# A change to a kernel

A Trainium2 kernel in raw Bass. Each change is traced through the code before it is run; then its result is given, and at the end why.

## The inputs

The reference program's inputs, by name, type and shape:

~~~text
x: float32 [3125, 256]
src: int32 [53125]
dst: int32 [53125]
edge_weight: float32 [53125]
L0_gnn_W0: float32 [128, 256]
L0_gnn_b0: float32 [128]
L0_gnn_W1: float32 [128, 128]
L0_gnn_b1: float32 [128]
L0_mix_wq: float32 [256, 256]
L0_mix_wk: float32 [256, 256]
L0_mix_wv: float32 [256, 256]
L0_mix_wo: float32 [256, 256]
L0_mix_bo: float32 [256]
L0_mix_ln_k_g: float32 [64]
L0_mix_ln_k_b: float32 [64]
L0_mix_ln_v_g: float32 [64]
L0_mix_ln_v_b: float32 [64]
L0_ffn_gate_w: float32 [256, 8]
L0_ffn_gate_b: float32 [8]
L0_ffn_w1: float32 [8, 256, 1024]
L0_ffn_b1: float32 [8, 1024]
L0_ffn_w2: float32 [8, 1024, 256]
L0_ffn_b2: float32 [8, 256]
~~~

## The kernel

This version passes the check below. Parts that the changes do not touch are left out, as marked.

~~~python
from contextlib import ExitStack, contextmanager
import concourse.bass as bass
from concourse import mybir
from concourse.alu_op_type import AluOpType as ALU
F32 = mybir.dt.float32
BF16 = mybir.dt.bfloat16
F16 = mybir.dt.float16
I32 = mybir.dt.int32
ACT = mybir.ActivationFunctionType
AX_X = mybir.AxisListType.X
ds = bass.ds
N = 3125
E = 53125
D = 256
H = 128
P = 128
NT = 25
NE = 8
CAPX = 489
XS = 512
F = 1024
NH = 8
HD = 64
FMAX = 3.4028234663852886e38
LAST = N - (NT - 1) * P
NP = NT * P
NR = 25
NG = NT * NR
CAP = P
EP = 125
ET = E // EP
B5 = 5
NB = ET // B5
OHW = NG
MAGIC = float(1.5 * 2 ** 23)
CHUNK = 391
EPS = 1e-5
NWL = 18
NTR = 24
DW = 4
SLOTS = 5
def ge(eng, semaphore, value):
    if not isinstance(value, int) or value > 0:
        eng.wait_ge(semaphore, value)
def tiles(eng, step):
    for j in range(SLOTS):
        step(j, j)
    with eng.Fori(1, NT // SLOTS) as i:
        for s in range(SLOTS):
            step(i * SLOTS + s, s)
def tiles_ahead(eng, ahead, step):
    ahead(0, 0)
    for j in range(SLOTS):
        ahead(j + 1, (j + 1) % SLOTS)
        step(j, j)
    with eng.Fori(1, NT // SLOTS - 1) as i:
        for s in range(SLOTS):
            ahead(i * SLOTS + s + 1, (s + 1) % SLOTS)
            step(i * SLOTS + s, s)
    for s in range(SLOTS):
        j = NT - SLOTS + s
        if j + 1 < NT:
            ahead(j + 1, (s + 1) % SLOTS)
        step(j, s)
def straight_ahead(ahead, step):
    ahead(0, 0)
    for j in range(NT):
        if j + 1 < NT:
            ahead(j + 1, (j + 1) % SLOTS)
        step(j, j % SLOTS)
def graph_program(nc, a, out):
    ctx = ExitStack()
    with ctx:
        def sb(name, shape, dt=F32):
            return ctx.enter_context(nc.sbuf_tensor(name, shape, dt))
        def sem(name):
            return ctx.enter_context(nc.semaphore(name))
        def dram(name, shape, dt=F32):
            return nc.dram_tensor(name, shape, dt, kind="Internal").ap()
        rec_dram = dram("rec_dram", [CAP * NG, 4])
        adj_dram = dram("adj_dram", [NT, P, NP])
        xbuf_dram = dram("xbuf_dram", [NE * XS, D])
        ybuf_dram = dram("ybuf_dram", [NE * XS, D])
        X1 = sb("X1", [P, NT, D])
        XN = sb("XN", [P, NT, D])
        HT = sb("HT", [P, 2, NP])
        ADJ = sb("ADJ", [P, SLOTS, NP])
        P01 = sb("P01", [P, NT, D])
        Y = sb("Y", [P, NT, H])
# ... lines 90 to 100 left out
        yf = Y[:, :, :].rearrange("p t d -> p (t d)")
        recL = yf[:, 0:NG * 4].rearrange("p (g f) -> p g f", f=4)
        adjf = ADJ[:, :, :].rearrange("p s n -> p (s n)")
        oh = adjf[0:EP, 0:5 * 320].bitcast(BF16).rearrange("p (s n) -> p s n", s=5)
        junk = adjf[0:EP, 1600:1600 + 5 * 320].bitcast(BF16).rearrange("p (s n) -> p s n", s=5)
        zeros = adjf[:, 3200:3200 + NG * 4]
        iota_i = adjf[:, 6400:6400 + 640].bitcast(I32)
        iota_g = sb("iota_g", [P, 640], F16)
        iota_n = sb("iota_n", [P, P])
        ones_f = sb("ones_f", [P, P])
        ident = sb("ident", [P, P])
        before_f = sb("before_f", [P, P])
        before = sb("before", [P, P], BF16)
# ... lines 114 to 152 left out
        KC = adjf[:, 0:NT * 512].rearrange("p (t n) -> p t n", t=NT)
# ... lines 154 to 160 left out
        M = sb("M", [P, 2, D])
        bc = [HT[:, k, :].rearrange("p (g n) -> p g n", g=NR) for k in range(2)]
        br = [ADJ[:, 2 + k, :].rearrange("p (g n) -> p g n", g=NR) for k in range(2)]
# ... lines 164 to 166 left out
        LG = yf[:, 0:NT * NE].rearrange("p (t e) -> p t e", e=NE)
# ... lines 168 to 182 left out
        G = P01
# ... lines 184 to 195 left out
        ps = ctx.enter_context(nc.psum_tensor("ps", [P, 8, 512], F32))
# ... lines 197 to 211 left out
        s_hot = sem("s_hot")
        s_wgt = sem("s_wgt")
        s_tail = sem("s_tail")
        s_bmm = sem("s_bmm")
        s_bev = sem("s_bev")
        s_ast = [sem(f"s_ast{i}") for i in range(2)]
# ... lines 218 to 274 left out
        m_dve = sem("m_dve")
        m_carry = sem("m_carry")
        m_own = sem("m_own")
        m_copy = sem("m_copy")
# ... lines 279 to 295 left out
        def more_rounds(eng):
            count = eng.value_load(rounds[0:1, 0:1], min_val=1, max_val=E // CAP + 1)
            with eng.If(count > 1):
                with eng.Fori(1, count) as k:
                    yield k
        block = ctx.enter_context(nc.Block())
        @block.sync
        def _(sp):
            sp.dma_start(src_i, a["src"].rearrange("(p t) -> p t", t=ET)).then_inc(s_edge, 16)
            sp.dma_start(dst_i, a["dst"].rearrange("(p t) -> p t", t=ET)).then_inc(s_edge, 16)
            sp.dma_start(val, a["edge_weight"].rearrange("(p t) -> p t", t=ET)).then_inc(s_edge, 16)
            row = lambda name: a[name].rearrange("(a n) -> a n", a=1)
            half = lambda name: a[name].rearrange("(r p) n -> p r n", p=P)
            for dst, src in ((wk_n, half("L0_mix_wk")), (wv_n, half("L0_mix_wv")), (wo_n, half("L0_mix_wo")), (wq_n[:, :, :], half("L0_mix_wq")),
                             (W0_n, a["L0_gnn_W0"]), (W1_n, a["L0_gnn_W1"]), (b1_n, a["L0_ffn_b1"]), (gate_w[:, :, :], half("L0_ffn_gate_w")),
                             (bo_r, row("L0_mix_bo")), (gb1_r, row("L0_gnn_b1")), (gate_b, row("L0_ffn_gate_b")),
                             (vg_r, row("L0_mix_ln_v_g")), (vb_r, row("L0_mix_ln_v_b")),
                             (cols[:, 0:1], a["L0_gnn_b0"].rearrange("(p a) -> p a", a=1)),
                             (cols[0:HD, 1:2], a["L0_mix_ln_k_g"].rearrange("(p a) -> p a", a=1)),
                             (cols[HD:P, 1:2], a["L0_mix_ln_k_g"].rearrange("(p a) -> p a", a=1)),
                             (cols[0:HD, 2:3], a["L0_mix_ln_k_b"].rearrange("(p a) -> p a", a=1)),
                             (cols[HD:P, 2:3], a["L0_mix_ln_k_b"].rearrange("(p a) -> p a", a=1))):
                sp.dma_start(dst, src).then_inc(s_w, 16)
            sp.wait_ge(s_zero, 3)
            sp.dma_start(rec_dram.rearrange("(s g) f -> s (g f)", g=NG), zeros).then_inc(s_recz, 16)
            sp.dma_start(X1[:, 0:NT - 1, :], a["x"][0:(NT - 1) * P, :].rearrange("(j p) d -> p j d", p=P)).then_inc(s_x, 16)
            sp.wait_ge(s_const, 6)
            sp.dma_start(X1[0:LAST, NT - 1, :], a["x"][(NT - 1) * P:N, :]).then_inc(s_x, 16)
            for i in range(4):
                sp.dma_start(xbuf_dram.rearrange("(p c) d -> p (c d)", p=P)[:, i * 2048:(i + 1) * 2048], zeros[:, 0:2048]).then_inc(s_xz, 16)
            sp.wait_ge(s_scat[0], 16 * B5 * ((NB + 1) // 2))
            sp.wait_ge(s_scat[1], 16 * B5 * (NB // 2))
            sp.dma_start(recL.rearrange("p g f -> p (g f)"), rec_dram.rearrange("(s g) f -> s (g f)", g=NG)).then_inc(s_recl, 16)
            def store(j, slot):
                sp.wait_ge(s_bev, 7 * (j + 1))
                sp.dma_start(adj_dram[ds(j, 1), :, :].rearrange("a p n -> p (a n)"), ADJ[:, slot, :]).then_inc(s_ast[slot], 16)
            with sp.Fori(0, NT // 2) as i:
                store(i * 2, 0)
                store(i * 2 + 1, 1)
            store(NT - 1, 0)
            sp.wait_ge(s_ast[0], 16 * (NT // 2 + 1))
            sp.wait_ge(s_ast[1], 16 * (NT // 2))
            sp.wait_ge(s_rounds, 1)
            with more_rounds(sp) as k:
                sp.wait_ge(m_zero, k)
                sp.dma_start(rec_dram.rearrange("(s g) f -> s (g f)", g=NG), zeros).then_inc(m_clear, 16)
                sp.wait_ge(m_scat, 16 * ET)
                sp.dma_start(recL.rearrange("p g f -> p (g f)"), rec_dram.rearrange("(s g) f -> s (g f)", g=NG)).then_inc(m_recl, 16)
                with sp.Fori(0, NT) as j:
                    tile = k * NT + j - NT
                    sp.dma_start(ADJ[:, 0, :], adj_dram[ds(j, 1), :, :].rearrange("a p n -> p (a n)")).then_inc(m_load, 16)
                    sp.wait_ge(m_add, tile * NR + NR)
                    sp.dma_start(adj_dram[ds(j, 1), :, :].rearrange("a p n -> p (a n)"), ADJ[:, 0, :]).then_inc(m_store, 16)
                    sp.wait_ge(m_store, tile * 16 + 16)
                    sp.sem_inc(m_carry, 1)
            for half in range(2):
                def load(j, slot, first):
                    if not (first and half == 0):
                        sp.wait_ge(s_tile, half * NT + j - SLOTS + 1)
                    sp.dma_start(ADJ[:, slot, 0:4 * CHUNK],
                                 adj_dram[ds(j, 1), :, half * 4 * CHUNK:(half + 1) * 4 * CHUNK].rearrange("a p n -> p (a n)")).then_inc(s_ald[slot], 16)
                for j in range(SLOTS):
                    load(j, j, True)
                with sp.Fori(1, NT // SLOTS) as i:
                    for j in range(SLOTS):
                        load(i * SLOTS + j, j, False)
            for l in (0, 1):
                def load(j, slot):
                    if l == 0:
                        if isinstance(j, int):
                            sp.wait_ge(s_tile, 2 * NT - SLOTS + 1 + j)
                        else:
                            sp.wait_ge(s_zt[0], j - SLOTS + 1)
                    else:
                        if isinstance(j, int):
                            sp.wait_ge(s_zt[0], NT - SLOTS + 1 + j)
                        else:
                            sp.wait_ge(s_zt[1], j - SLOTS + 1)
                    sp.dma_start(ADJ[:, slot, 0:8 * CHUNK], adj_dram[ds(j, 1), :, 0:8 * CHUNK].rearrange("a p n -> p (a n)")).then_inc(s_ald[slot], 16)
                tiles(sp, load)
            sp.wait_ge(s_zt[1], NT)
            sp.dma_start(b2_b, a["L0_ffn_b2"].rearrange("e d -> (e d)").partition_broadcast(P)).then_inc(s_b2, 16)
            def weights(e, s):
                sp.dma_start(w1s[:, s, :, :], a["L0_ffn_w1"][ds(e, 1), :, :].rearrange("a (c p) f -> p (a c) f", p=P)).then_inc(s_wl[s], 16)
                sp.dma_start(w2s[:, s, :, :], a["L0_ffn_w2"][ds(e, 1), :, :].rearrange("a (c p) f -> p (a c) f", p=P)).then_inc(s_wl[s], 16)
            def tokens(e, s):
                sp.dma_start(xbs[:, s, :, :], xbuf_dram[ds(e * XS, XS), :].rearrange("(c p) f -> p c f", p=P)).then_inc(s_wl[s], 16)
            def ystore(e, s):
                sp.wait_ge(s_yv, 4 * (e + 1))
                sp.dma_start(ybuf_dram[ds(e * XS, XS), :].rearrange("(c p) f -> p c f", p=P), ybs[:, s, :, :]).then_inc(s_yst[s], 16)
# ... lines 386 to 397 left out
            for j in range(NT):
                sp.wait_ge(s_fin, j + 1)
                n = P if j < NT - 1 else LAST
                sp.dma_start(out[j * P:j * P + n, :], XN[0:n, j, :]).then_inc(s_out, 16)
            sp.wait_ge(s_odd, 1)
# ... lines 403 to 410 left out
        def _(gp):
# ... lines 412 to 426 left out
            def scatter(b, q):
                gp.wait_ge(s_idx, b + 1)
                gp.wait_ge(s_rec, b + 1)
                if not isinstance(b, int):
                    gp.wait_ge(s_carry, b)
                gp.tensor_tensor(dummy[:, 0:1], dummy[:, 1:2], dummy[:, 2:3], ALU.add).then_inc(s_carry, 1)
                for i in range(B5):
                    gp.indirect_dma_start(rec_dram[:, :], bass.IndirectOffsetOnAxis(ap=idx5[:, q, i:i + 1], axis=0),
                                          rec5[:, q, i, :], None, bounds_check=CAP * NG - 1, oob_is_err=False).then_inc(s_scat[q], 16)
            scatter(0, 0)
            with gp.Fori(0, NB // 2) as m:
                scatter(m * 2 + 1, 1)
                scatter(m * 2 + 2, 0)
            gp.wait_ge(s_ast[0], 16 * (NT // 2 + 1))
            gp.wait_ge(s_ast[1], 16 * (NT // 2))
            gp.wait_ge(s_rounds, 1)
            with more_rounds(gp) as k:
                gp.wait_ge(m_idx, k)
                gp.sem_inc(m_carry, 1)
                gp.memset(zeros, 0.0).then_inc(m_zero, 1)
                gp.wait_ge(m_clear, k * 16)
                gp.sem_inc(m_carry, 1)
                with gp.Fori(0, NB) as b:
                    batch = k * NB + b - NB
# ... lines 451 to 454 left out
                    for i in range(B5):
                        gp.indirect_dma_start(rec_dram[:, :], bass.IndirectOffsetOnAxis(ap=idx5[:, 0, i:i + 1], axis=0),
                                              rec5[:, 0, i, :], None, bounds_check=CAP * NG - 1, oob_is_err=False).then_inc(m_scat, 16)
                    gp.wait_ge(m_scat, b * (16 * B5) + 16 * B5)
                    gp.wait_ge(m_own, batch + 1)
                gp.wait_ge(m_recl, k * 16)
                gp.sem_inc(m_carry, 1)
                gp.inc_swdge_sem([m_scat], [16 * ET], mode="sub")
            gp.wait_ge(s_slot, 1)
            gp.wait_ge(s_xz, 64)
            for j in range(NT):
                n = P if j < NT - 1 else LAST
                gp.indirect_dma_start(xbuf_dram[:, :], bass.IndirectOffsetOnAxis(ap=sidx[0:n, j:j + 1], axis=0),
                                      XN[0:n, j, :], None, bounds_check=NE * XS - 1, oob_is_err=False).then_inc(s_disp, 16)
            for s in range(2):
                gp.wait_ge(s_yst[s], 16 * NE // 2)
            for j in range(NT):
                n = P if j < NT - 1 else LAST
                gp.indirect_dma_start(G[0:n, j, :], None, ybuf_dram[:, :],
                                      bass.IndirectOffsetOnAxis(ap=gidx[0:n, j:j + 1], axis=0)).then_inc(s_gat[j], 16)
        @block.scalar
        def _(act):
            act.wait_ge(s_prep, 1)
            def batch(b, q, first):
                if not first:
                    act.wait_ge(s_scat[q], 16 * B5 * ((b - q) // 2) if isinstance(b, int) else first_wait(b, q))
                nc.scalar.copy(rec5[:, q, :, :], rec[:, ds(b * B5, B5), :]).then_inc(s_rec, 1)
            batch(0, 0, True)
            batch(1, 1, True)
            batch(2, 0, False)
            with act.Fori(1, NB // 2) as m:
                for k, q in ((1, 1), (2, 0)):
                    act.wait_ge(s_scat[q], (m + (1 if q == 0 else 0)) * (16 * B5))
                    nc.scalar.copy(rec5[:, q, :, :], rec[:, ds((m * 2 + k) * B5, B5), :]).then_inc(s_rec, 1)
            act.wait_ge(s_var, 1)
            nc.scalar.activation(lnr[:, :], lnb[:, :], ACT.Sqrt).then_inc(s_root, 1)
            def kv(j, s):
                act.wait_ge(phase["mixa", "prod"], j + 1)
                bank = ps[:, 5 + s % 3, :]
                nc.scalar.copy(KC[:, ds(j, 1), :].rearrange("p a d -> p (a d)"), bank)
                ge(act, s_hred, j - SLOTS + 1)
                nc.scalar.activation(sq[:, s, :], bank, ACT.Square).then_inc(s_sq, 1)
            act.wait_ge(s_recz, 16)
            act.wait_ge(s_xz, 64)
            tiles(act, kv)
            act.wait_ge(s_hvar, 1)
            nc.scalar.activation(hrs[:, :], hvar[:, :], ACT.Sqrt).then_inc(s_hroot, 1)
            def evac(j, slot, first):
                for q in range(7):
                    w = 4 if q < 6 else 1
                    if q == 0 and not first:
                        act.wait_ge(s_ast[slot], j * 8 if slot == 0 else (j - 1) * 8)
                    act.wait_ge(s_bmm, j * NR + min(4 * q + 4, NR))
                    dst = ADJ[:, slot, :].rearrange("p (r g) -> p r g", g=NR)[:, :, 4 * q:4 * q + w]
                    nc.scalar.copy(dst, ps[:, q, 0:w * P].rearrange("p (g r) -> p r g", r=P)).then_inc(s_bev, 1)
            def weigh(j, k):
                act.wait_ge(s_hot, 2 * j + 1)
                act.sem_inc(m_carry, 1)
                for g in range(DW, NR):
                    nc.scalar.activation(bc[k][:, g, :], bc[k][:, g, :], ACT.Copy, scale=recL[:, ds(j * NR + g, 1), 2]).then_inc(s_wgt, 1)
            weigh(0, 0)
            weigh(1, 1)
            evac(0, 0, True)
            weigh(2, 0)
            evac(1, 1, True)
            with act.Fori(1, NT // 2) as i:
                weigh(i * 2 + 1, 1)
                evac(i * 2, 0, False)
                weigh(i * 2 + 2, 0)
                evac(i * 2 + 1, 1, False)
            evac(NT - 1, 0, False)
            act.wait_ge(s_xn, NT)
            for half in range(2):
                def st(j, slot, first):
                    if not (first and half == 0):
                        act.wait_ge(s_tile, half * NT + j - SLOTS + 1)
                    nc.scalar.copy(stage[:, slot, :], XN[:, ds(j, 1), :].rearrange("p a d -> p (a d)")).then_inc(s_stage, 1)
                for j in range(SLOTS):
                    st(j, j, True)
                with act.Fori(1, NT // SLOTS) as i:
                    for j in range(SLOTS):
                        st(i * SLOTS + j, j, False)
                act.wait_ge(s_tile, (half + 1) * NT)
                for dd in range(2):
                    for q in range(4):
                        c = (half * 4 + q) * CHUNK
                        nc.scalar.copy(HT[:, dd, c:c + CHUNK], ps[:, dd * 4 + q, 0:CHUNK]).then_inc(s_acc, 1)
            def tanh(l):
                def step(j, s):
                    act.wait_ge(s_sum[l], j + 1)
                    t = P01[:, ds(j, 1), l * H:(l + 1) * H].rearrange("p a d -> p (a d)")
                    nc.scalar.activation(t, t, ACT.Tanh).then_inc(s_tanh[l], 1)
                return step
            def tanh0(j, s):
                act.wait_ge(s_sum[0], j + 1)
                nc.scalar.activation(work[:, s, 0:H], work[:, s, 0:H], ACT.Tanh).then_inc(s_tanh[0], 1)
            for l in (0, 1):
                def st(j, s):
                    if l == 0:
                        if isinstance(j, int):
                            act.wait_ge(phase["hn", "turned"], NT)
                            act.wait_ge(phase["hn", "read"], NT)
                        else:
                            act.wait_ge(s_zt[0], j - SLOTS + 1)
                        nc.scalar.copy(stage[:, s, 0:H], Y[:, ds(j, 1), :].rearrange("p a d -> p (a d)")).then_inc(s_stage, 1)
                    else:
                        if isinstance(j, int):
                            act.wait_ge(phase["sm0", "turned"], NT)
                            act.wait_ge(s_sm[0], NT)
                        else:
                            act.wait_ge(s_zt[1], j - SLOTS + 1)
                        nc.scalar.copy(stage[:, s, 0:H], P01[:, ds(j, 1), 0:H].rearrange("p a d -> p (a d)")).then_inc(s_stage, 1)
# ... lines 567 to 574 left out
                for q in range(8):
                    c = q * CHUNK
                    if l == 0:
                        nc.scalar.activation(HT[:, 0, c:c + CHUNK], ps[:, q, 0:CHUNK], ACT.Identity, bias=cols[:, 0:1]).then_inc(s_z[l], 1)
                    else:
                        nc.scalar.copy(HT[:, 0, c:c + CHUNK], ps[:, q, 0:CHUNK]).then_inc(s_z[l], 1)
                def ex(j, s):
                    act.wait_ge(s_nm[l], j + 1)
                    ge(act, s_sm[0] if l == 0 else s_sum[1], j - SLOTS + 1)
                    nc.scalar.activation(work[:, s, 0:H], ps[:, s % 3, 0:H], ACT.Exp, bias=nmx[:, s:s + 1],
                                         accum_out=rsum[:, s:s + 1]).then_inc(s_ex[l], 1)
                if l == 0:
                    tiles(act, ex)
                else:
                    tiles_ahead(act, ex, tanh(1))
            act.wait_ge(s_var, 2)
# ... lines 591 to 593 left out
            def rows_out(e, s):
                for c in range(2):
                    act.wait_ge(s_xbt, 2 * e + c + 1)
                    nc.scalar.copy(xbT[:, s, c, :], ps[:, c, :]).then_inc(s_xbv, 1)
            def hidden(e):
                for f in range(8):
                    act.wait_ge(s_hid, 8 * e + f + 1)
                    if f == 0:
                        ge(act, s_y, 4 * e)
                    nc.scalar.activation(hmT[:, f, 0:CAPX], ps[:, 2 + f % 3, 0:CAPX], ACT.Relu, bias=b1T[:, f, ds(e, 1)]).then_inc(s_hidv, 1)
# ... lines 604 to 613 left out
        def _(dve):
            v = nc.vector
            chain = [0]
            def link(ins):
                chain[0] += 1
                ins.then_inc(s_dve, 1)
                dve.wait_ge(s_dve, chain[0])
# ... lines 621 to 657 left out
            dve.wait_ge(s_zero, 3)
            def onehot(t, slot):
                v.tensor_scalar(oh[:, slot, 0:NG], iota_g[0:EP, 0:NG], key[:, ds(t, 1)], None, ALU.is_equal).then_inc(s_oh, 1)
            def rank(t, i, par, q):
                dve.wait_ge(s_rank, t + 1)
                v.tensor_tensor_reduce(out=junk[:, i % 5, 0:NG], in0=ps[0:EP, 2 * par:2 * par + 2, :].rearrange("p b n -> p (b n)")[:, 0:NG],
                                       in1=oh[:, i % 5, 0:NG], scale=1.0, scalar=0.0, op0=ALU.mult, op1=ALU.add,
                                       accum_out=pos5[:, q, i % 5:i % 5 + 1]).then_inc(s_rankrd, 1)
                onehot(t + 2, (i + 2) % 5)
            def slots(b, q, wait):
                if wait is not None:
                    dve.wait_ge(s_scat[q], wait)
                dve.wait_ge(s_rankrd, (b + 1) * B5)
                v.scalar_tensor_tensor(out=idx5[:, q, :], in0=pos5[:, q, :], scalar=float(NG),
                                       in1=key[:, ds(b * B5, B5)], op0=ALU.mult, op1=ALU.add).then_inc(s_idx, 1)
                v.tensor_copy(pos_all[:, ds(b * B5, B5)], pos5[:, q, :])
# ... lines 674 to 708 left out
            def col(n):
                return ps[:, n // 4, (n % 4) * P:(n % 4 + 1) * P]
# ... lines 711 to 720 left out
            for c in range(2):
                link(v.tensor_reduce(hm[:, c, :], wkvT[:, c, :].rearrange("p (h d) -> p h d", d=HD), AX_X, ALU.add))
                link(v.tensor_scalar(hm[:, c, :], hm[:, c, :], 1.0 / HD, None, ALU.mult))
                w = wkvT[:, c, :].rearrange("p (h d) -> p h d", d=HD)
                link(v.tensor_tensor(w, w, hm[:, c, :].unsqueeze(2).to_broadcast([P, NH, HD]), ALU.subtract))
            v.memset(zpad[:, :], 0.0).then_inc(s_wtv, 1)
            def turn(tag):
                def step(j, s):
                    dve.wait_ge(phase[tag, "turned"], j + 1)
                    ge(dve, phase[tag, "prod"], j - SLOTS + 1)
                    v.tensor_copy(work[:, s, :], ps[:, s, 0:D]).then_inc(phase[tag, "xt"], 1)
                return step
            def hsum(j, s):
                dve.wait_ge(s_sq, j + 1)
                v.tensor_reduce(hvar[:, ds(j * NH, NH)], sq[:, s, :].rearrange("p (h d) -> p h d", d=HD), AX_X, ALU.add).then_inc(s_hred, 1)
# ... lines 736 to 745 left out
            def normed(j, s):
                ge(dve, s_kvt, j - SLOTS + 1)
                v.tensor_tensor(khat[:, s, :].rearrange("p (h d) -> p h d", d=HD),
                                KC[:, ds(j, 1), :].rearrange("p a (h d) -> p (a h) d", d=HD),
                                hrs[:, ds(j * NH, NH)].unsqueeze(2).to_broadcast([P, NH, HD]), ALU.mult).then_inc(s_khat, 1)
            tiles(dve, normed)
            dve.wait_ge(s_kvt, NT)
            for c in range(2):
                sv = ps[:, 6, c * P:(c + 1) * P].rearrange("p (h d) -> p h d", d=HD)
                g_v = gvb[:, 0, :].unsqueeze(1).to_broadcast([P, 2, HD])
                b_v = gvb[:, 1, :].unsqueeze(1).to_broadcast([P, 2, HD])
                t = work[:, 0, 0:P].rearrange("p (h d) -> p h d", d=HD)
                u = work[:, 1, 0:P].rearrange("p (h d) -> p h d", d=HD)
                k2 = kvp[:, c, :].rearrange("p (h d) -> p h d", d=HD)
                link(v.tensor_tensor(k2, ps[:, 4 + c, 0:P].rearrange("p (h d) -> p h d", d=HD), g_v, ALU.mult))
                link(v.tensor_copy(kvc[:, c, 0:1], ps[:, 2 + c, 0:1]))
                link(v.tensor_scalar(t, b_v, kvc[:, c, 0:1], None, ALU.mult))
                link(v.tensor_tensor(k2, k2, t, ALU.add))
                link(v.tensor_scalar(k2, k2, cols[:, 1:2], None, ALU.mult))
                link(v.tensor_tensor(t, sv, g_v, ALU.mult))
                link(v.tensor_scalar(u, b_v, float(N), None, ALU.mult))
                link(v.tensor_tensor(t, t, u, ALU.add))
                link(v.tensor_scalar(t, t, cols[:, 2:3], None, ALU.mult))
                link(v.tensor_tensor(k2, k2, t, ALU.add))
                link(v.tensor_scalar(k2, k2, 1.0 / N, None, ALU.mult))
                link(v.memset(kvp[0:HD, c, HD:P], 0.0))
                link(v.memset(kvp[HD:P, c, 0:HD], 0.0))
            v.engine_nop().then_inc(s_kvp, 1)
            dve.wait_ge(s_t1, 1)
            v.tensor_copy(work[:, 0, :], ps[:, 0, 0:D])
            v.tensor_copy(work[:, 1, :], ps[:, 1, 0:D]).then_inc(s_t1v, 1)
            dve.wait_ge(s_m, 1)
            v.tensor_copy(M[:, 0, :], ps[:, 2, 0:D])
            v.tensor_copy(M[:, 1, :], ps[:, 3, 0:D]).then_inc(s_mv, 1)
            def mixed(j, s):
                dve.wait_ge(phase["mixb", "prod"], j + 1)
                xj = X1[:, ds(j, 1), :].rearrange("p a d -> p (a d)")
                v.tensor_tensor(xj, xj, ps[:, 5 + s % 3, 0:D], ALU.add).then_inc(phase["mixb", "read"], 1)
            tiles_ahead(dve, turn("mixb"), mixed)
            dve.wait_ge(s_recl, 16)
            def pairs(j, k, first):
                if not first:
                    dve.wait_ge(s_bmm, (j - 1) * NR)
                for g in range(DW):
                    n = ds(j * NR + g, 1)
                    v.tensor_scalar(bc[k][:, g, :], iota_n[:, :], recL[:, n, 0], recL[:, n, 2], ALU.is_equal, ALU.mult)
                v.tensor_tensor(bc[k][:, DW:NR, :], iota_n[:, :].unsqueeze(1).to_broadcast([P, NR - DW, P]),
                                recL[:, ds(j * NR + DW, NR - DW), 0].unsqueeze(2).to_broadcast([P, NR - DW, P]), ALU.is_equal).then_inc(s_hot, 1)
                v.tensor_tensor(br[k], iota_n[:, :].unsqueeze(1).to_broadcast([P, NR, P]),
                                recL[:, ds(j * NR, NR), 1].unsqueeze(2).to_broadcast([P, NR, P]), ALU.is_equal).then_inc(s_hot, 1)
            pairs(0, 0, True)
            pairs(1, 1, True)
            with dve.Fori(1, NT // 2) as i:
                pairs(i * 2, 0, False)
                pairs(i * 2 + 1, 1, False)
            pairs(NT - 1, 0, False)
            dve.wait_ge(s_bmm, NG)
            v.memset(HT[:, :, 8 * CHUNK:NP], 0.0).then_inc(s_tail, 1)
            dve.wait_ge(s_rounds, 1)
            with more_rounds(dve) as k:
                v.tensor_scalar(pos_all, pos_all, -float(CAP), None, ALU.add).then_inc(m_dve, 1)
                dve.wait_ge(m_dve, k * 3 - 2)
                v.tensor_scalar(big_all, pos_all, 0.0, 1.0e8, ALU.is_lt, ALU.mult).then_inc(m_dve, 1)
                v.scalar_tensor_tensor(out=low_all, in0=pos_all, scalar=float(NG), in1=key[:, 0:ET], op0=ALU.mult, op1=ALU.add).then_inc(m_dve, 1)
                dve.wait_ge(m_dve, k * 3)
                v.tensor_tensor(idx_all, low_all, big_all, ALU.add).then_inc(m_idx, 1)
                dve.wait_ge(m_recl, k * 16)
                dve.sem_inc(m_carry, 1)
                with dve.Fori(0, NT) as j:
                    tile = k * NT + j - NT
                    dve.wait_ge(m_load, tile * 16 + 16)
                    dve.sem_inc(m_carry, 1)
                    with dve.Fori(0, NR) as r:
                        block_n = tile * NR + r
                        g = ds(j * NR + r, 1)
                        v.tensor_scalar(ohc[:, 0, :], iota_n[:, :], recL[:, g, 0], recL[:, g, 2], ALU.is_equal, ALU.mult)
                        v.tensor_scalar(ohr[:, 0, :], iota_n[:, :], recL[:, g, 1], None, ALU.is_equal).then_inc(m_pair, 1)
                        dve.wait_ge(m_mm, block_n + 1)
                        part = ADJ[:, 0, :].rearrange("p (r g) -> p r g", g=NR)[:, :, ds(r, 1)].rearrange("p r a -> p (r a)")
                        v.tensor_tensor(part, part, ps[:, 7, 0:P], ALU.add).then_inc(m_add, 1)
                        dve.wait_ge(m_add, block_n + 1)
            def hrow(j, s):
                dve.wait_ge(phase["hn", "turned"], j + 1)
                v.tensor_copy(XN[:, j, :], ps[:, s, 0:D])
                v.tensor_copy(Y[:, j, :], ps[:, s, D:D + H]).then_inc(phase["hn", "read"], 1)
            for j in range(NT):
                hrow(j, j % 7)
            for l in (0, 1):
                def mx(j, s):
                    dve.wait_ge(phase[f"sm{l}", "turned"], j + 1)
                    ge(dve, s_ex[l], j - SLOTS + 1)
                    v.tensor_reduce(nmx[:, s:s + 1], ps[:, s % 3, 0:H], AX_X, ALU.max, negate=True).then_inc(s_nm[l], 1)
                def scaled(j, s):
                    dve.wait_ge(s_ex[l], j + 1)
                    v.reciprocal(rrec[:, s:s + 1], rsum[:, s:s + 1]).then_inc(s_rr[l], 1)
                    dve.wait_ge(s_rr[l], j + 1)
                    o = P01[:, ds(j, 1), l * H:(l + 1) * H].rearrange("p a d -> p (a d)")
                    if l == 0:
                        v.tensor_scalar(o, work[:, s, 0:H], rrec[:, s:s + 1], None, ALU.mult).then_inc(s_sm[0], 1)
                    else:
                        v.scalar_tensor_tensor(out=o, in0=work[:, s, 0:H], scalar=rrec[:, s:s + 1],
                                               in1=XN[:, ds(j, 1), H:2 * H].rearrange("p a d -> p (a d)"),
                                               op0=ALU.mult, op1=ALU.add).then_inc(s_sum[1], 1)
                tiles_ahead(dve, mx, scaled)
                if l == 0:
                    def summed(j, s):
                        if isinstance(j, int) and j < SLOTS:
                            dve.wait_ge(s_sm[0], NT)
                        else:
                            dve.wait_ge(s_x1h, j - SLOTS + 1)
                        v.tensor_tensor(work[:, s, 0:H], P01[:, ds(j, 1), 0:H].rearrange("p a d -> p (a d)"),
                                        XN[:, ds(j, 1), 0:H].rearrange("p a d -> p (a d)"), ALU.add).then_inc(s_sum[0], 1)
                    def added0(j, s):
                        dve.wait_ge(s_tanh[0], j + 1)
                        xj = X1[:, ds(j, 1), 0:H].rearrange("p a d -> p (a d)")
                        v.tensor_tensor(xj, xj, work[:, s, 0:H], ALU.add).then_inc(s_x1h, 1)
                    tiles_ahead(dve, summed, added0)
            def added(j, s):
                dve.wait_ge(s_tanh[1], j + 1)
                xj = X1[:, ds(j, 1), H:2 * H].rearrange("p a d -> p (a d)")
                v.tensor_tensor(xj, xj, P01[:, ds(j, 1), H:2 * H].rearrange("p a d -> p (a d)"), ALU.add).then_inc(s_x1, 1)
            def stats(j, s):
                dve.wait_ge(s_x1, j + 1)
                v.bn_stats(bst[:, ds(j, 1), :].rearrange("p a d -> p (a d)"), X1[:, ds(j, 1), :].rearrange("p a d -> p (a d)")).then_inc(s_stats, 1)
# ... lines 870 to 876 left out
            def logit(j, s):
                dve.wait_ge(phase["gate", "prod"], j + 1)
                v.tensor_copy(LG[:, ds(j, 1), :].rearrange("p a d -> p (a d)"), ps[:, 5 + s % 3, 0:NE]).then_inc(phase["gate", "read"], 1)
# ... lines 880 to 882 left out
            def wide(t):
                return t.unsqueeze(2).to_broadcast([P, NT, NE])
# ... lines 885 to 906 left out
            link(v.tensor_tensor(kp[:, :], keep, total, ALU.mult))
            link(v.tensor_scalar(total, pos, float(CAPX), -1.0, ALU.min, ALU.add))
            link(v.scalar_tensor_tensor(out=gidx[:, :], in0=eid, scalar=float(XS), in1=total, op0=ALU.mult, op1=ALU.add))
            link(v.tensor_scalar(keep, keep, -1.0e6, 1.0e6 - 1.0, ALU.mult, ALU.add))
# ... lines 911 to 915 left out
            def yblock(e, s):
                for c in range(4):
                    n = min(P, CAPX - c * P)
                    dve.wait_ge(s_y, 4 * e + c + 1)
                    if c == 0:
                        ge(dve, s_yst[s], 16 * ((e - s) // 2) if isinstance(e, int) else yblock.turns)
                    v.tensor_tensor(ybs[0:n, s, c, :], ps[0:n, 5 + c % 2, 0:D], b2_b[0:n, ds(e * D, D)], ALU.add).then_inc(s_yv, 1)
            link(v.memset(ybs, 0.0))
# ... lines 924 to 931 left out
            for j in range(NT):
                n = P if j < NT - 1 else LAST
                dve.wait_ge(s_gat[j], 16)
                v.scalar_tensor_tensor(out=XN[0:n, j, :], in0=G[0:n, j, :], scalar=kp[0:n, j:j + 1], in1=X1[0:n, j, :],
# ... lines 936 to 942 left out
            with dve.If(dve.value_load(odd[0:1, 0:1], min_val=0, max_val=1) > 0):
                dve.wait_ge(s_out, 16 * NT)
                for j in range(NT):
                    n = P if j < NT - 1 else LAST
                    g = G[0:n, j, :]
                    link(v.tensor_scalar(g, g, kp[0:n, j:j + 1], None, ALU.mult))
                    link(v.tensor_scalar(nanm[0:n, 0, :], g, FMAX, None, ALU.is_gt))
                    link(v.tensor_scalar(nanm[0:n, 1, :], g, -FMAX, None, ALU.is_lt))
                    link(v.copy_predicated(g, nanm[0:n, 0, :], big[0:n, :].to_broadcast([n, D])))
                    link(v.copy_predicated(g, nanm[0:n, 1, :], nbig[0:n, :].to_broadcast([n, D])))
                    link(v.tensor_tensor(nanm[0:n, 0, :], g, g, ALU.not_equal))
                    link(v.copy_predicated(g, nanm[0:n, 0, :], zpad[0:n, :].to_broadcast([n, D])))
                    v.tensor_tensor(XN[0:n, j, :], X1[0:n, j, :], g, ALU.add).then_inc(s_fixed, 1)
        @block.tensor
        def _(pe):
            pe.wait_ge(s_constv, 1)
            def ranks(t, i, par, first):
                acc = ps[0:EP, 2 * par:2 * par + 2, :].rearrange("p b n -> p (b n)")
                start = first and t < 2
                if not start:
                    pe.wait_ge(s_rankrd, t - 1)
                pe.wait_ge(s_oh, t + 1)
                for n, (lhs, s) in enumerate(((notbefore, (i - 2) % 5), (ones_b, (i - 1) % 5), (before, i % 5))):
                    for c0, c1 in ((0, 512), (512, NG)):
                        last = nc.tensor.matmul(acc[:, c0:c1], lhs[0:EP, 0:EP], oh[:, s, c0:c1],
                                                start=bool(start and n == 0), stop=True, skip_group_check=True)
                last.then_inc(s_rank, 1)
            for t in range(3 * B5):
                ranks(t, t % 5, t % 2, True)
            with pe.Fori(1, NB // 2) as m:
                for i in range(10):
                    ranks(m * 10 + 5 + i, i % 5, (1 + i) % 2, False)
            def blocks(j, par, first):
                pe.wait_ge(s_hot, 2 * j + 2)
                for g in range(NR):
                    q, k = g // 4, g % 4
                    if k == 0 and not first:
                        pe.wait_ge(s_bev, (j - 1) * 7 + q + 1)
                    if g >= DW:
                        pe.wait_ge(s_wgt, j * (NR - DW) + g - DW + 1)
                    nc.tensor.matmul(ps[:, q, k * P:(k + 1) * P], bc[par][:, g, :], br[par][:, g, :], start=True, stop=True).then_inc(s_bmm, 1)
            pe.wait_ge(s_rankrd, ET)
            pe.wait_ge(s_max, 1)
            nc.tensor.transpose(ps[0:1, 7, 0:EP], pmax[:, :], ident[0:EP, 0:EP]).then_inc(s_max, 1)
            pe.wait_ge(s_w, 16 * NWL)
            def flip(dst, src, n=P):
                return nc.tensor.transpose(dst, src, ident[0:n, 0:n])
            for w, name in enumerate((wk_n, wv_n)):
                for r in range(2):
                    for c in range(2):
                        flip(ps[:, c, w * D + r * P:w * D + (r + 1) * P], name[:, r, c * P:(c + 1) * P]).then_inc(s_wt, 1)
            for r in range(2):
                for c in range(2):
                    flip(ps[:, 2, c * D + r * P:c * D + (r + 1) * P], wo_n[:, r, c * P:(c + 1) * P]).then_inc(s_wt, 1)
            for c in range(2):
                flip(ps[:, 3, c * P:(c + 1) * P], W0_n[:, c * P:(c + 1) * P]).then_inc(s_wt, 1)
            flip(ps[:, 3, 2 * P:3 * P], W1_n).then_inc(s_wt, 1)
            for f in range(8):
                flip(ps[:, 4, f * NE:(f + 1) * NE], b1_n[:, f * P:(f + 1) * P], NE).then_inc(s_wt, 1)
            nc.tensor.matmul(ps[:, 4, 64:64 + 2 * HD], ones_f[0:1, :], rows[:, 2 * D + NE:2 * D + NE + 2 * HD], start=True, stop=True).then_inc(s_wt, 1)
            def turns(tag, ready):
                def step(j, s):
                    pe.wait_ge(ready, j + 1)
                    ge(pe, phase[tag, "xt"], j - SLOTS + 1)
                    flip(ps[:, s, 0:P], XN[:, j, 0:P])
                    flip(ps[:, s, P:2 * P], XN[:, j, P:2 * P]).then_inc(phase[tag, "turned"], 1)
                return step
            def product(tag, weight, width, bias, read):
                def step(j, s):
                    pe.wait_ge(phase[tag, "xt"], j + 1)
                    ge(pe, read, j - 1)
                    o = ps[:, 5 + s % 3, 0:width]
                    nc.tensor.matmul(o, work[:, s, 0:P], weight[:, 0, :], start=True, stop=False)
                    last = nc.tensor.matmul(o, work[:, s, P:2 * P], weight[:, 1, :], start=False, stop=bias is None)
                    if bias is not None:
                        last = nc.tensor.matmul(o, ones_f[0:1, :], bias, start=False, stop=True)
                    last.then_inc(phase[tag, "prod"], 1)
                return step
            pe.wait_ge(s_wtv, 1)
            straight_ahead(turns("mixa", s_xn), product("mixa", wkvT, 2 * D, None, s_sq))
            def kvprod(j, s):
                pe.wait_ge(s_khat, j + 1)
                first = isinstance(j, int) and j == 0
                for c in range(2):
                    kh = khat[:, s, c * P:(c + 1) * P]
                    nc.tensor.matmul(ps[:, 4 + c, 0:P], kh, khat[:, s, D + c * P:D + (c + 1) * P], start=first, stop=True, skip_group_check=True)
                    nc.tensor.matmul(ps[:, 2 + c, 0:1], kh, ones_f[:, 0:1], start=first, stop=True, skip_group_check=True)
                nc.tensor.matmul(ps[:, 6, 0:D], ones_f[:, :], khat[:, s, D:2 * D], start=first, stop=True, skip_group_check=True).then_inc(s_kvt, 1)
            tiles(pe, kvprod)
            pe.wait_ge(s_kvp, 1)
            for c in range(2):
                last = nc.tensor.matmul(ps[:, c, 0:D], kvp[:, c, :], wq_n[:, c, :], start=True, stop=True)
            last.then_inc(s_t1, 1)
            pe.wait_ge(s_t1v, 1)
# ... lines 1037 to 1042 left out
            pe.wait_ge(phase["mixb", "read"], NT)
            blocks(0, 0, True)
            blocks(1, 1, False)
            with pe.Fori(1, NT // 2) as i:
                blocks(i * 2, 0, False)
                blocks(i * 2 + 1, 1, False)
            blocks(NT - 1, 0, False)
            pe.wait_ge(s_bev, 7 * NT)
            with more_rounds(pe) as k:
                with pe.Fori(0, NG) as g:
                    block_n = k * NG + g - NG
                    pe.wait_ge(m_pair, block_n + 1)
                    nc.tensor.matmul(ps[:, 7, 0:P], ohc[:, 0, :], ohr[:, 0, :], start=True, stop=True).then_inc(m_mm, 1)
                    pe.wait_ge(m_add, block_n + 1)
            def spmm1(half):
                def tile(j, slot, loaded, first):
                    pe.wait_ge(s_ald[slot], loaded)
                    pe.wait_ge(s_stage, half * NT + j + 1)
                    for dd in range(2):
                        for q in range(4):
                            last = nc.tensor.matmul(ps[:, dd * 4 + q, 0:CHUNK], stage[:, slot, dd * H:(dd + 1) * H],
                                                    ADJ[:, slot, q * CHUNK:(q + 1) * CHUNK], start=first, stop=True, skip_group_check=True)
                    last.then_inc(s_tile, 1)
# ... lines 1066 to 1079 left out
            for j in range(NT):
# ... lines 1081 to 1085 left out
                nc.tensor.matmul(ps[:, b, D:D + H], t[0], W0T[:, 0, :], start=True, stop=False, skip_group_check=True)
                nc.tensor.matmul(ps[:, b, D:D + H], t[1], W0T[:, 1, :], start=False, stop=True, skip_group_check=True).then_inc(phase["hn", "turned"], 1)
            pe.wait_ge(phase["hn", "read"], NT)
            for l in (0, 1):
                def ztile(j, s):
                    k = (2 + l) * (NT // SLOTS)
                    pe.wait_ge(s_ald[s], (k + 1) * 16 if isinstance(j, int) else (ztile.i + k + 1) * 16)
                    pe.wait_ge(s_stage, (2 + l) * NT + j + 1)
                    first = isinstance(j, int) and j == 0
                    for q in range(8):
                        last = nc.tensor.matmul(ps[:, q, 0:CHUNK], stage[:, s, 0:H], ADJ[:, s, q * CHUNK:(q + 1) * CHUNK],
                                                start=first, stop=True, skip_group_check=True)
                    last.then_inc(s_zt[l], 1)
# ... lines 1099 to 1104 left out
                for j in range(NT):
                    pe.wait_ge(s_z[l], min(max(3, (j * P + P - 1) // CHUNK + 1), 8))
                    ge(pe, s_ex[l], j - 1)
                    o = ps[:, j % SLOTS % 3, 0:H]
# ... lines 1109 to 1111 left out
                    else:
                        nc.tensor.matmul(o, t, W1T[:, :], start=True, stop=False)
                        nc.tensor.matmul(o, ones_f[0:1, :], gb1_r, start=False, stop=True).then_inc(phase["sm1", "turned"], 1)
                pe.wait_ge(s_ex[l], NT)
            straight_ahead(turns("gate", s_xn2), product("gate", gate_w, NE, gate_b, phase["gate", "read"]))
            pe.wait_ge(s_one8, 1)
            oh8 = OH8[:, :, :].rearrange("p t e -> p (t e)")
            nc.tensor.matmul(ps[:, 0, 0:NT * NE], upto[:, :], oh8, start=True, stop=True)
            nc.tensor.matmul(ps[:, 1, 0:NT * NE], ones_f[:, :], oh8, start=True, stop=True).then_inc(s_cnt, 1)
            pe.wait_ge(s_slot, 1)
            def rows_in(e, s, loaded):
                pe.wait_ge(s_wl[s], loaded)
                ge(pe, s_xbv, 2 * e)
                for c in range(2):
                    for b in range(4):
                        last = flip(ps[:, c, b * P:(b + 1) * P], xbs[:, s, b, c * P:(c + 1) * P])
                    last.then_inc(s_xbt, 1)
            def up(e, s):
                pe.wait_ge(s_xbv, 2 * e + 2)
                for f in range(8):
                    ge(pe, s_hidv, 8 * e + f - 2)
                    for c in range(2):
                        last = nc.tensor.matmul(ps[:, 2 + f % 3, 0:CAPX], w1s[:, s, c, f * P:(f + 1) * P], xbT[:, s, c, 0:CAPX],
                                                start=(c == 0), stop=(c == 1))
                    last.then_inc(s_hid, 1)
            def down(e, s):
                pe.wait_ge(s_hidv, 8 * e + 8)
                for c in range(4):
                    n = min(P, CAPX - c * P)
                    ge(pe, s_yv, 4 * e + c - 1)
                    o = ps[0:n, 5 + c % 2, 0:D]
                    for f in range(8):
                        last = nc.tensor.matmul(o, hmT[:, f, c * P:c * P + n], w2s[:, s, f, :], start=(f == 0), stop=(f == 7))
                    last.then_inc(s_y, 1)
# ... lines 1146 to 1158 left out
            pe.wait_ge(s_check, 1)
            nc.tensor.matmul(ps[0:1, 0, 0:1], check[:, :], ones_f[:, 0:1], start=True, stop=True).then_inc(s_check, 1)
_INS = ["x", "src", "dst", "edge_weight", "L0_gnn_W0", "L0_gnn_b0", "L0_gnn_W1", "L0_gnn_b1", "L0_mix_wq", "L0_mix_wk", "L0_mix_wv",
        "L0_mix_wo", "L0_mix_bo", "L0_mix_ln_k_g", "L0_mix_ln_k_b", "L0_mix_ln_v_g", "L0_mix_ln_v_b", "L0_ffn_gate_w", "L0_ffn_gate_b",
        "L0_ffn_w1", "L0_ffn_b1", "L0_ffn_w2", "L0_ffn_b2"]
def kernel(**inputs):
# ... lines 1165 to 1169 left out
    for name in _INS:
        v = np.ascontiguousarray(inputs[name])
        arrays[f"in_{name}"] = v
        aps[name] = nc.dram_tensor(f"in_{name}", v.shape, mybir.dt.from_np(v.dtype), kind="ExternalInput").ap()
    out = nc.dram_tensor("out_0", (N, D), F32, kind="ExternalOutput").ap()
# ... lines 1175 to 1178 left out
~~~

## The check

Each version is built for the chip and then run in the instruction-level simulator with its race detector on. The run must end, and the outputs must be finite and agree with the reference within bounds. A version can fail by a data race, a semaphore race, a deadlock, NaN or inf, wrong values, a read of memory that it has not written, or a refusal by the build. The simulator fills memory that was never written with NaN and refuses most reads of bytes that still belong to an earlier tile. The race detector takes semaphore waits and drains, with what follows from them, as order. Queue order serves between TensorE's matmuls and transposes, except in the row-tile case below; on another engine it does not order a compute instruction's write after an earlier compute instruction's read, whatever the distance. It also counts as data races, when nothing orders them, two engines on one PSUM bank and 32-partition quadrant, reads included; two matmuls from different row tiles of one tiling mode into one bank and quadrant; and two Pool instructions in which different Q7 cores both read or both write the same 16 partitions, the cores being counted from each operand's start partition. A wait on an engine's compute instruction covers its earlier compute instructions. Most reads of SBUF or PSUM bytes last written under another tensor's name are refused, padding included.

## Change 1, to the kernel above

~~~diff
--- before.py
+++ after.py
@@ -328,7 +328,7 @@
             sp.dma_start(recL.rearrange("p g f -> p (g f)"), rec_dram.rearrange("(s g) f -> s (g f)", g=NG)).then_inc(s_recl, 16)
             def store(j, slot):
                 sp.wait_ge(s_bev, 7 * (j + 1))
-                sp.dma_start(adj_dram[ds(j, 1), :, :].rearrange("a p n -> p (a n)"), ADJ[:, slot, :]).then_inc(s_ast[slot], 16)
+                sp.dma_start(adj_dram[ds(j, 1), :, 0:800].rearrange("a p n -> p (a n)"), ADJ[:, slot, 0:800]).then_inc(s_ast[slot], 16)
             with sp.Fori(0, NT // 2) as i:
                 store(i * 2, 0)
                 store(i * 2 + 1, 1)
~~~

### Trace

1. The diff has one hunk, in `store(j, slot)` on the SP queue. The DMA from `ADJ[:, slot, :]` to `adj_dram[ds(j, 1), :, :]` shrinks from NP = 3200 columns to columns 0:800 on both sides. The semaphore `s_ast[slot]`, its increment of 16, the wait `s_bev >= 7 * (j + 1)` and the slot index keep their form. Buffers touched: ADJ (SBUF) and `adj_dram` (an Internal DRAM tensor, [25, 128, 3200]).

2. Is the new operand legal? The destination `adj_dram[ds(j,1), :, 0:800]` has shape [1, 128, 800]. The rearrange `"a p n -> p (a n)"` merges a size-1 dim with n, giving [128, 800] with row step 3200. The same form with a sliced last dim appears in the load `adj_dram[ds(j, 1), :, half * 4 * CHUNK:(half + 1) * 4 * CHUNK].rearrange("a p n -> p (a n)")`, so the shape arithmetic is sound. The source is [128, 800] fp32, 3200 bytes per partition. The shapes match, both are fp32 and the last dim is contiguous. No build objection follows from this.

3. Do semaphore counts change? Each store still adds 16 to `s_ast[slot]`. Slot 0 receives j = 0, 2, ..., 24, which is 13 stores or 208 = 16 * (12 + 1). Slot 1 receives 12 stores or 192 = 16 * 12. SP's waits `16 * (NT // 2 + 1)` and `16 * (NT // 2)` are met. In `evac`, j = 2 on slot 0 waits `j * 8` = 16, one store; j = 3 on slot 1 waits `(j - 1) * 8` = 16; j = 24 waits 192, twelve stores. All are reachable, so no hang arises here.

4. Does the narrower read open a race on ADJ? The ScalarE evacuation writes all 3200 columns of the slot: `dst` takes, for each q, columns r * 25 + 4q to 4q + w. The DMA reads a subset of the former bytes after all seven `s_bev` increments of tile j. The next write of that slot still waits on its store. The old order covers the smaller access.

5. Who writes `adj_dram[j, :, 800:3200]` now? The first writer in the printed code is `store`. The other is in `more_rounds(sp)`: it loads all of `adj_dram[ds(j, 1), :, :]` into `ADJ[:, 0, :]`, adds, and stores the full row back. That block runs only when `count > 1`; it reads before it writes, so even there the missing columns are not initialised by an earlier store. No printed line zeroes `adj_dram`; `zeros` goes to `rec_dram` and `xbuf_dram` only.

6. Who reads those columns first? With count = 1 the rounds are skipped and SP reaches the half loops. Half 0 loads, for j = 0, columns 0 : 4 * 391 = 0:1564 into `ADJ[:, 0, 0:4 * CHUNK]`. Columns 0:800 hold this run's data; columns 800:1564, that is 764 columns on all 128 partitions, were never written. Half 1 loads 1564:3128, none of it written. The `l` loops load 0:3128, again with 2328 unwritten columns.

7. Could ADJ's own leftover contents stand in? The load overwrites `ADJ[:, slot, 0:1564]` from DRAM, so the SBUF data of the evacuation is replaced by the DRAM bytes. For slot 2 to 4 the same holds. Nothing preserves the correct columns.

8. What does the failure look like first? The simulator fills unwritten memory with NaN. The load is a DMA out of an Internal DRAM tensor, and its source bytes are NaN fill. If the copy itself is not stopped, the first consumer is `spmm1`: the matmul with `ADJ[:, slot, q * CHUNK:(q + 1) * CHUNK]`, q = 2 covering columns 782:1173. NaN in the moving operand gives NaN in `ps[:, dd * 4 + 2, ...]`, which is copied to HT and then carried on to the later layers and output. So two reports compete for the same cause: the read of never-written memory at the load, or NaN found on the way.

9. Which report comes first? The check states that the simulator fills never-written memory with NaN, and that it refuses most reads of bytes that still belong to an earlier tile and most reads of SBUF or PSUM bytes last written under another tensor's name. The DRAM columns belong to no earlier tensor in the printed lines, so the refusal for stale bytes does not apply. What is stated for purely unwritten bytes is the NaN fill, which then surfaces as a non-finite value at the DMA or at the matmul. The Trainium skill does not say how the simulator labels it.

10. The remaining spaces: part of `spmm1` is left out, but its printed matmuls and the printed load already carry the unwritten columns. Races, counts and legality closed in steps 2 to 4. The fault is certain on every schedule: 2400 of 3200 columns of each adjacency tile are never stored and 2328 of them are loaded. The forecast is a failure with NaN on the way, with a reported read of unwritten memory as the close alternative.

Verdict before the run: it produces NaN or inf (chance of passing: 2 in 100).

### Result

The version produced NaN or inf.

~~~text
NonfiniteError: adj_dram has 97792 nan elements, 48.84910485933504%
~~~

## Why change 1 failed

Another version passed the same check. Against the failing version (the hunks that bear on the fault; 4 others are left out):

~~~diff
--- before.py
+++ after.py
@@ -328,7 +329,7 @@
             sp.dma_start(recL.rearrange("p g f -> p (g f)"), rec_dram.rearrange("(s g) f -> s (g f)", g=NG)).then_inc(s_recl, 16)
             def store(j, slot):
                 sp.wait_ge(s_bev, 7 * (j + 1))
-                sp.dma_start(adj_dram[ds(j, 1), :, 0:800].rearrange("a p n -> p (a n)"), ADJ[:, slot, 0:800]).then_inc(s_ast[slot], 16)
+                sp.dma_start(adj_dram[ds(j, 1), :, :].rearrange("a p n -> p (a n)"), ADJ[:, slot, :]).then_inc(s_ast[slot], 16)
             with sp.Fori(0, NT // 2) as i:
                 store(i * 2, 0)
                 store(i * 2 + 1, 1)
~~~

`store` copies only columns 0:800 of each 3200-column tile into `adj_dram`; columns 800:3200 get no other printed initial write. The half-0 load on SP then reads `adj_dram[ds(j, 1), :, half * 4 * CHUNK:(half + 1) * 4 * CHUNK]`, columns 0:1564.

The message matches that read exactly. 1564 - 800 = 764 columns, times 128 partitions, is 97792 elements; 128 × 1564 = 200192, and 97792 / 200192 = 48.8491 %. A load in `more_rounds(sp)` would take all 3200 columns, 75 % unwritten, so it is not the reported read. The message names no `j`; tile 0 in slot 0 is likely.

The deciding rule is the stated one, that the simulator fills unwritten memory with NaN, together with the code's column ranges.

The hunk shown restores the full `adj_dram[ds(j, 1), :, :]` and `ADJ[:, slot, :]`. That is a cure: all columns later loaded are then stored. The load lines are not in the hunk shown, and the kernel at the top passes with them, protected there by the full-width store.

A chip would be harmed too (not run): the code never delivers the computed columns, so the products would use whatever the DRAM held.

The trace in hindsight. The forecast was right. Steps 5 and 6 decided it: the missing writer, and the first load with 764 unwritten columns on 128 partitions, which is the reported count.

Step 7 is false in "For slot 2 to 4 the same holds": `evac` writes only slots 0 and 1, so slots 2 to 4 hold no evacuated data to replace; `br` occupies slots 2 and 3. The finding does not depend on it.

The doubt in steps 8 and 9, how the read would be labelled, is settled: the error names `adj_dram` itself and so reports NaN at the load, before any matmul of `spmm1` uses the loaded columns. The 48.85 % also shows the half-0 load was the first to report. Step 10's mention of partly omitted `spmm1` did not matter. No second fault was named.

To carry over. When a change narrows a store to a DRAM scratch tensor, compare its column range with that of every later load of the tensor; semaphore counts can stay correct while the loads read columns that were not written.
